# A change to a kernel

A Trainium2 kernel in raw Bass. Each change is traced through the code before it is run; then its result is given, and at the end why.

## The inputs

From the reference program:

~~~python
kernel_name = 'mk_adj_preln_d4_adj_r2_39b4b2'
~~~

The reference program's inputs, by name, type and shape:

~~~text
x: float32 [2048, 256]
adj: float32 [2048, 2048]
L0_gnn_Wks: float32 [8, 256, 64]
L0_gnn_Wqs: float32 [8, 256, 64]
L0_gnn_Wvs: float32 [8, 256, 64]
L0_gnn_Wo: float32 [8, 64, 256]
L1_gnn_W: float32 [256, 256]
L1_gnn_b: float32 [256]
L2_gnn_W1: float32 [128, 256]
L2_gnn_b1: float32 [128]
L2_gnn_W2: float32 [256, 128]
L2_gnn_b2: float32 [256]
L3_gnn_W_node: float32 [256, 256]
L3_gnn_b_node: float32 [256]
L3_gnn_K: float32 [4, 256, 256]
L3_gnn_A_self: float32 [4, 256]
L3_gnn_A_neigh: float32 [4, 256]
~~~

## The kernel

This version passes the check below. Parts that the changes do not touch are left out, as marked.

~~~python
from contextlib import ExitStack
import concourse.bass as bass
from concourse import mybir
F32 = mybir.dt.float32
F32R = mybir.dt.float32r
BF16 = mybir.dt.bfloat16
U8 = mybir.dt.uint8
ALU = mybir.AluOpType
ACT = mybir.ActivationFunctionType
AX = mybir.AxisListType
P = 128
N = 2048
D = 256
HEADS = 8
HD = 64
PAIRS = HEADS // 2
TILES = N // P
DC = D // P
BANK = 512
QUARTERS = N // BANK
CHUNKS = HEADS * QUARTERS
GAT_HEADS = 4
DX = D + GAT_HEADS
# ... lines 24 to 29 left out
HUGE = 3.0e38
def ds(i, size):
    return bass.ds(i * size, size)
def wait(eng, sem, value):
    if isinstance(value, int) and value <= 0:
        return
    eng.wait_ge(sem, value)
def wait_apart(eng, sem, value, passed):
    wait(eng, sem, value)
    if not isinstance(value, int):
        eng.sem_inc(passed, 1)
def stack_queries(eng, q_hi, q_lo, q_stack, p, stacked):
    for half in range(2):
        src = slice(half * HD, (half + 1) * HD)
# ... lines 44 to 48 left out
def project_keys_values(nc, x, adj, q_hi, q_lo, q_stack, k_stack, v, w, ident, eps, mv, rstd, row_sum,
                        col_count, dram):
    with ExitStack() as ctx:
        def sb(name, shape, dt=F32):
            return ctx.enter_context(nc.sbuf_tensor(name, shape, dt))
        def sem(name):
            return ctx.enter_context(nc.semaphore(name))
# ... lines 56 to 60 left out
        xc = sb("a_xc", [P, 2, D])
        hT = sb("a_hT", [P, 2, DC, BANK])
        turn_ps = [ctx.enter_context(nc.psum_tensor(f"a_turn{i}", [P, BANK], F32)) for i in range(2)]
# ... lines 64 to 144 left out
                def statistics(t):
                    if t % TPC == 0:
                        dve.wait_ge(x_loaded[t // TPC], 16)
                    nc.vector.bn_stats(stats[:, t, :], x[:, t, :]).then_inc(ln_step, 1)
                    dve.wait_ge(ln_step, t + 1)
                    nc.vector.bn_aggr(mv[:, t, :], stats[:, t, :]).then_inc(stats_ready, 1)
# ... lines 151 to 190 left out
                def deviation(t):
                    act.wait_ge(stats_ready, t + 1)
                    nc.scalar.activation(std[:, t:t + 1], mv[:, t, 1:2], ACT.Sqrt, bias=eps[:, :])\
                        .then_inc(std_ready, 1)
# ... lines 195 to 227 left out
                def turn(t):
                    pe.wait_ge(centred, t + 1)
                    wait(pe, relu_done, t - 1)
                    for d in range(DC):
                        last = nc.tensor.transpose(turn_ps[t % 2][:, d * P:(d + 1) * P],
                                                   xc[:, t % 2, d * P:(d + 1) * P], ident["i"][:, :])
                    last.then_inc(turned, 1)
# ... lines 235 to 265 left out
def build_mask(nc, dve, adj, own, ident, mask_step, done):
    nc.vector.tensor_scalar(adj, adj, -MASK_VAL, MASK_VAL, ALU.mult, ALU.add).then_inc(mask_step, 1)
    dve.wait_ge(mask_step, done + 1)
    nc.vector.tensor_tensor(own, own, ident["not"][:, :], ALU.mult).then_inc(mask_step, 1)
# ... lines 270 to 276 stand in the diff
        def sem(name):
            return ctx.enter_context(nc.semaphore(name))
        def ps(name):
            return ctx.enter_context(nc.psum_tensor(name, [P, BANK], F32))
        probs = sb("probs", [P, 4, N])
        probs_T = sb("probs_T", [P, 2, 2, BANK])
        xc = sb("b_xc", [P, D])
# ... lines 284 to 293 left out
        T = [ps(f"turn{i}") for i in range(2)]
        O = [ps(f"heads{i}") for i in range(2)]
        M = ps("misc")
        adj_loaded = sem("adj_loaded")
# ... lines 298 to 303 stand in the diff
        x_turned = sem("b_x_turned")
        relu_done = sem("b_relu_done")
# ... lines 306 to 310 left out
        scores_read = sem("scores_read")
# ... lines 312 to 332 left out
        with nc.Block() as block:
            @block.sync
            def _(sp):
                adj_rows = dram["adj"].rearrange("(t p) n -> t p n", p=P)
                def body(t, s, has_prev, has_cur, has_next):
                    if has_next:
                        wait_apart(sp, scores_read, CHUNKS * t, sp_passed)
                        sp.dma_start(mask[:, 1 - s, :], adj_rows[ds(t + 1, 1), :, :].rearrange("a p n -> (a p) n"))\
                            .then_inc(adj_loaded, 16)
                        for p in range(PAIRS):
                            wait_apart(sp, q_split, t + 1, sp_passed)
# ... lines 344 to 349 stand in the diff
                    if has_next:
                        pool.wait_ge(adj_loaded, 16 * (t + 1))
                        wait(pool, counted, t)
                        nc.gpsimd.tensor_tensor(col_count[:, :], mask[:, 1 - s, :], col_count[:, :], ALU.add)\
# ... lines 354 to 357 left out
            def _(dve):
# ... lines 359 to 369 left out
                def mask_scores(t, s, pair, j):
                    half, c = divmod(j, QUARTERS)
# ... lines 372 to 479 left out
            def _(pe):
# ... lines 481 to 533 left out
                def body(t, s, has_prev, has_cur, has_next):
                    for pair in range(PAIRS):
# ... lines 536 to 538 left out
                        for k in range(QUARTERS):
# ... lines 540 to 566 left out
                            if k == 0 and pair == 2 and has_next:
                                wait(pe, x_added, t)
                                pe.wait_ge(inv_copied, g - 1)
                                turn_x(t + 1)
                            if k == 2 and pair == 2 and has_next:
# ... lines 572 to 578 stand in the diff
        def sem(name):
# ... lines 580 to 586 stand in the diff
        xc = sb("c_xc", [P, 2, D])
        hT = sb("c_hT", [P, 2, DC, P])
        y = sb("y", [P, 2, DX])
        yr = sb("yr", [P, D])
        stats = sb("c_stats", [P, 6])
        mv = sb("c_mv", [P, 2, 2])
# ... lines 593 to 602 stand in the diff
        ones_b = sb("ones_b", [P, 1], BF16)
        in_deg_inv = sb("in_deg_inv", [P, TILES])
        r = sb("r", [P, TILES])
        r_any = sb("r_any", [P, TILES])
        scores = sb("gat_scores", [P, TILES, GAT_HEADS])
# ... lines 608 to 610 left out
        y_sum = sb("y_sum", [P, D])
        all_sum_T = sb("all_sum_T", [P, DC, P])
        all_k = sb("all_k", [P, GAT_HEADS, D])
        u = sb("u", [P, 2, D])
        acc = sb("acc", [P, 2, D])
        w2a = sb("w2a", [P, D])
        w2b = sb("w2b", [P, DC, P])
        w2b_T = sb("w2b_T", [P, D])
# ... lines 619 to 625 stand in the diff
        sum_ps = [ps("sum0"), ps("sum1")]
# ... lines 627 to 636 stand in the diff
        prep_act = sem("prep_act")
        ln_step = sem("c_ln_step")
# ... lines 639 to 641 left out
        deg_ready = sem("deg_ready")
        deg_root = sem("deg_root")
        x_step = sem("x_step")
# ... lines 645 to 647 left out
        dense_ready = sem("dense_ready")
        y_step = sem("y_step")
# ... lines 650 to 657 stand in the diff
        gat_exp = sem("gat_exp")
        z_ready = sem("z_ready")
        z_step = sem("z_step")
# ... lines 661 to 668 stand in the diff
            return ap.rearrange("p a d -> p (a d)")
        def over_ticks(eng, tick, first=2, lead=0):
            def peeled(t):
                tick(t, t % 2, lambda lag: 0 <= t - lag < TILES)
            for t in range(first):
                peeled(t)
            with eng.Fori(first // 2, TILES // 2 - lead) as i:
                for s in range(2):
                    tick(2 * i + s, s, lambda lag: True)
            for t in range(TILES - 2 * lead, TILES + 2):
                peeled(t)
        with nc.Block() as block:
            @block.sync
            def _(sp):
# ... lines 683 to 717 stand in the diff
                    sp.dma_start(out_rows[ds(t, 1), :, :].rearrange("a p d -> (a p) d"), acc[:, s, :])\
                        .then_inc(out_stored[s], 16)
                with sp.Fori(0, TILES // 2) as i:
                    for s in range(2):
                        store(2 * i + s, s)
                for s in range(2):
                    wait_apart(sp, out_stored[s], 16 * TILES // 2, sp_passed)
            @block.gpsimd
            def _(pool):
                nc.gpsimd.memset(ones[:, :], 1.0).then_inc(prep_pool, 1)
# ... lines 728 to 733 stand in the diff
                    nc.gpsimd.tensor_tensor(y_sum[:, :], y[:, s, 0:D], y_sum[:, :], ALU.add)\
                        .then_inc(y_summed, 1)
# ... lines 736 to 741 left out
            def _(dve):
                def statistics(n, t, s):
                    nc.vector.bn_stats(stats[:, :], one(x[:, ds(t, 1), :])).then_inc(ln_step, 1)
                    wait_apart(dve, ln_step, n + 1, dve_passed)
                    nc.vector.bn_aggr(mv[:, s, :], stats[:, :]).then_inc(stats_ready, 1)
                def center(n, t, s):
                    own = one(x[:, ds(t, 1), :])
                    dve.wait_ge(std_ready, n + 1)
                    nc.vector.reciprocal(rstd[:, s:s + 1], std[:, s:s + 1]).then_inc(rstd_ready, 1)
                    dve.wait_ge(rstd_ready, n + 1)
                    wait(dve, x_turned, n - 1)
                    nc.vector.tensor_scalar(xc[:, s, :], own, mv[:, s, 0:1], rstd[:, s:s + 1],
                                            ALU.subtract, ALU.mult).then_inc(centred, 1)
                def finish_y(layer, t, s):
                    n = (layer - 1) * TILES + t
                    width = DX if layer == 3 else D
# ... lines 758 to 765 stand in the diff
                            .then_inc(y_step, 1)
                        full = yr[:, :]
                    elif layer == 3:
                        nc.vector.tensor_copy(one(scores[:, ds(t, 1), :]), y[:, s, D:DX]).then_inc(y_step, 1)
# ... lines 770 to 773 left out
                    dve.wait_ge(y_step, YS * n + 2)
                    to = parts[layer % 2]
                    hi = to[:, ds(t, 1), 0, :].rearrange("p a d -> p (a d)")
                    lo = to[:, ds(t, 1), 1, :].rearrange("p a d -> p (a d)")
                    nc.vector.tensor_copy(hi, full).then_inc(y_step, 1)
# ... lines 779 to 829 stand in the diff
                        if live(0):
                            scale = in_deg_inv if layer == 1 else r
                            own = one(x[:, ds(t, 1), :])
                            dve.wait_ge(sums_ready, n + 1)
                            nc.vector.scalar_tensor_tensor(out=own, in0=sum_ps[s][:, 0:D], scalar=scale[:, ds(t, 1)],
                                                           in1=own, op0=ALU.mult, op1=ALU.add).then_inc(x_step, 1)
# ... lines 836 to 875 left out
                def out_tick(t, s, live):
                    if live(0):
                        n = 2 * TILES + t
                        dve.wait_ge(sums_ready, n + 1)
                        wait(dve, x_turned, n + TILES - 1)
                        nc.vector.tensor_copy(u[:, s, :], sum_ps[s][:, 0:D]).then_inc(x_step, 1)
# ... lines 882 to 887 stand in the diff
                        if isinstance(o, int):
                            wait(dve, out_stored[s], 16 * (o // 2))
# ... lines 890 to 892 left out
                        for h in range(GAT_HEADS):
                            src = all_k[:, h, :]
# ... lines 895 to 913 left out
            def _(act):
# ... lines 915 to 923 left out
                def deviation(n, s):
                    act.wait_ge(stats_ready, n + 1)
                    nc.scalar.activation(std[:, s:s + 1], mv[:, s, 1:2], ACT.Sqrt, bias=eps[:, :])\
                        .then_inc(std_ready, 1)
                def widen(n, t, s):
# ... lines 929 to 989 stand in the diff
                    pe.wait_ge(centred, n + 1) if src is xc else pe.wait_ge(x_step, XS * (n - TILES) + 2)
                    wait(pe, h_ready, n)
                    for d in range(DC):
                        last = nc.tensor.transpose(turn_ps[0][:, d * P:(d + 1) * P],
                                                   src[:, s, d * P:(d + 1) * P], ident["i"][:, :])
                    last.then_inc(x_turned, 1)
                def dense(layer, n, s):
                    pe.wait_ge(h_ready, n + 1)
                    wait(pe, y_step, YS * (n - 2) + 1)
                    weights, width = ((w1, D), (w2, D), (w3, DX))[layer - 1]
                    for d in range(DC):
# ... lines 1001 to 1106 stand in the diff
                        o = t - 2
                        pe.wait_ge(h_ready, n - 2 + TILES + 1)
                        wait(pe, z_step, 2 * GAT_HEADS * (o - 1))
# ... lines 1110 to 1116 left out
def build(nc, dram, out):
    with ExitStack() as ctx:
        def sb(name, shape, dt=F32):
            return ctx.enter_context(nc.sbuf_tensor(name, shape, dt))
        x = sb("x", [P, TILES, D])
        ident = {name: sb("ident_" + name, [P, P]) for name in ("i", "not", "bias")}
# ... lines 1123 to 1128 stand in the diff
            w = {"q": heads.enter_context(nc.sbuf_tensor("wq", [P, DC, HEADS * HD], F32)),
# ... lines 1130 to 1143 stand in the diff
def kernel(**inputs):
    import numpy as _np
# ... lines 1146 to 1149 left out
    arrays, dram = {}, {}
    for name in _INS:
        a = _np.ascontiguousarray(inputs[name])
        arrays[f"in_{name}_dram"] = a
        dram[name] = nc.dram_tensor(f"in_{name}_dram", a.shape, _mybir.dt.from_np(a.dtype),
# ... lines 1155 to 1159 left out
~~~

## The check

Each version is built for the chip and then run in the instruction-level simulator with its race detector on. The run must end, and the outputs must be finite and agree with the reference within bounds. A version can fail by a data race, a semaphore race, a deadlock, NaN or inf, wrong values, a read of memory that it has not written, or a refusal by the build. The simulator fills memory that was never written with NaN and refuses most reads of bytes that still belong to an earlier tile.

## Change 1, to the kernel above

~~~diff
--- before.py
+++ after.py
@@ -270,7 +270,8 @@
     dve.wait_ge(mask_step, done + 2)
     nc.vector.tensor_tensor(own, own, ident["bias"][:, :], ALU.add).then_inc(mask_step, 1)
     dve.wait_ge(mask_step, done + 3)
-def attend(nc, x, mask, q_hi, q_lo, q_stack, k_stack, v, w, ident, mv, rstd, row_sum, col_count, dram):
+def attend(nc, x, mask, q_hi, q_lo, q_stack, k_stack, v, w, ident, mv, rstd, row_sum, col_count,
+           w1, bias1, dram):
     with ExitStack() as ctx:
         def sb(name, shape, dt=F32):
             return ctx.enter_context(nc.sbuf_tensor(name, shape, dt))
@@ -298,6 +299,7 @@
         sp_passed = sem("b_sp_passed")
         dve_passed = sem("b_dve_passed")
         mask_step = sem("mask_step")
+        next_loaded = sem("next_loaded")
         counted = sem("counted")
         rows_summed = sem("rows_summed")
         centred = sem("b_centred")
@@ -344,6 +346,14 @@
                             wait_apart(sp, scores_ready, CHUNKS * t + 2 * QUARTERS * (p + 1), sp_passed)
                             stack_queries(sp, q_hi, q_lo, q_stack, p, q_stacked[p])
                 over_tiles(sp, body)
+                sp.dma_start(w1[:, :, :], dram["L1_gnn_W"].rearrange("(c p) o -> p c o", p=P))\
+                    .then_inc(next_loaded, 16)
+                sp.dma_start(bias1[:, :], dram["L1_gnn_b"].rearrange("(a n) -> a n", a=1).broadcast_to([P, D]))\
+                    .then_inc(next_loaded, 16)
+                for n in range(2):
+                    sp.wait_ge(scores_read, CHUNKS * (TILES - 1 + n))
+                    sp.dma_start(mask[:, n, :], adj_rows[n, :, :]).then_inc(next_loaded, 16)
+                sp.wait_ge(next_loaded, 16 * 4)
             @block.gpsimd
             def _(pool):
                 def body(t, s, has_prev, has_cur, has_next):
@@ -572,7 +582,7 @@
                                 pe.wait_ge(inv_copied, g)
                                 project_queries(t + 1)
                 over_tiles(pe, body)
-def graph_layers(nc, x, ident, eps, row_sum, col_count, dram, out):
+def graph_layers(nc, x, adj, ident, eps, row_sum, col_count, w1, bias1, dram, out):
     with ExitStack() as ctx:
         def sb(name, shape, dt=F32):
             return ctx.enter_context(nc.sbuf_tensor(name, shape, dt))
@@ -580,7 +590,6 @@
             return ctx.enter_context(nc.semaphore(name))
         def ps(name):
             return ctx.enter_context(nc.psum_tensor(name, [P, BANK], F32))
-        adj = sb("adj_in", [P, 2, N])
         adj_T = sb("adj_T", [P, TILES, N], U8)
         block_T = sb("block_T", [P, 2, N], F32R)
         parts = [sb(f"parts{i}", [P, TILES, 2, D], F32R) for i in range(2)]
@@ -593,10 +602,9 @@
         std = sb("c_std", [P, 2])
         rstd = sb("c_rstd", [P, 2])
         deg1 = sb("deg1", [P, TILES])
-        w1 = sb("w1", [P, DC, D])
         w2 = sb("w2", [P, DC, D])
         w3 = sb("w3", [P, DC, DX])
-        bias = sb("bias", [P, 3, DX])
+        bias = sb("bias", [P, 2, DX])
         gat_k = sb("gat_k", [P, DC, GAT_HEADS, D])
         ones = sb("ones", [P, P])
         ident_r = sb("ident_r", [P, P], F32R)
@@ -619,7 +627,7 @@
         wn_T = sb("wn_T", [P, DC, D])
         a_bc = sb("a_bc", [P, 2, GAT_HEADS, D])
         va = sb("va", [P, DC, GAT_HEADS])
-        va_junk = sb("va_junk", [P, D])
+        k_a = [all_k[:, :, :], a_bc[:, 1, :, :]]
         b_col = sb("b_col", [P, 1 + DC])
         b_bc = sb("b_bc", [P, 1 + DC, P])
         turn_ps = [ps("c_turn0"), ps("c_turn1")]
@@ -627,10 +635,12 @@
         small_ps = ps("small")
         dense_ps = [ps("dense0"), ps("dense1")]
         z_ps = [[dense_ps[0], dense_ps[1]], [turn_ps[1], ps("z3")]]
-        loaded = sem("weights_loaded")
+        adj_banks = [sum_ps[0], sum_ps[1], turn_ps[1], z_ps[1][1]]
+        w2_loaded = sem("w2_loaded")
+        w3_loaded = sem("w3_loaded")
         sp_passed = sem("c_sp_passed")
         dve_passed = sem("c_dve_passed")
-        adj_in = [sem("adj_in0"), sem("adj_in1")]
+        adj_in = [[sem(f"adj_in{s}_half{half}") for half in range(2)] for s in range(2)]
         prep_pool = sem("prep_pool")
         prep_dve = sem("prep_dve")
         prep_pe = sem("prep_pe")
@@ -650,8 +660,7 @@
         y_split = sem("y_split")
         y_summed = sem("y_summed")
         adj_turned = sem("adj_turned")
-        adj_kept_even = sem("adj_kept_even")
-        adj_kept_odd = sem("adj_kept_odd")
+        adj_kept = sem("adj_kept")
         block_ready = sem("block_ready")
         sums_ready = sem("sums_ready")
         gat_step = sem("gat_step")
@@ -661,8 +670,8 @@
         out_ready = sem("tile_out_ready")
         out_stored = [sem("out_stored0"), sem("out_stored1")]
         QB = BANK // P
-        LOADS = 14
-        VECTORS = 3 + 1 + DC * GAT_HEADS + 1 + DC
+        W2_LOADS = 5
+        W3_LOADS = 2 * DC + 3
         YS = 3
         XS = 2
         def one(ap):
@@ -683,35 +692,36 @@
                 adj_rows = dram["adj"].rearrange("(t p) n -> t p n", p=P)
                 def flat_bc(ap, n):
                     return ap.rearrange("(a n) -> a n", a=1).broadcast_to([P, n])
-                def load_adj(t, s):
-                    sp.dma_start(adj[:, s, :], adj_rows[ds(t, 1), :, :].rearrange("a p n -> (a p) n"))\
-                        .then_inc(adj_in[s], 16)
-                sp.dma_start(w1[:, :, :], dram["L1_gnn_W"].rearrange("(c p) o -> p c o", p=P)).then_inc(loaded, 16)
-                sp.dma_start(bias[:, 0, 0:D], flat_bc(dram["L1_gnn_b"], D)).then_inc(loaded, 16)
-                load_adj(0, 0)
-                load_adj(1, 1)
-                sp.dma_start(w2a[:, :], dram["L2_gnn_W1"]).then_inc(loaded, 16)
-                sp.dma_start(w2b[:, :, :], dram["L2_gnn_W2"].rearrange("(c p) m -> p c m", p=P)).then_inc(loaded, 16)
-                sp.dma_start(bias[:, 1, 0:D], flat_bc(dram["L2_gnn_b2"], D)).then_inc(loaded, 16)
-                sp.dma_start(w3[:, :, 0:D], dram["L3_gnn_W_node"].rearrange("(c p) o -> p c o", p=P)).then_inc(loaded, 16)
-                sp.dma_start(bias[:, 2, 0:D], flat_bc(dram["L3_gnn_b_node"], D)).then_inc(loaded, 16)
+                def next_adj(t, s):
+                    for half in range(2):
+                        cols = slice(half * N // 2, (half + 1) * N // 2)
+                        wait_apart(sp, adj_turned, QUARTERS * (t - 2) + 2 * (half + 1), sp_passed)
+                        sp.dma_start(adj[:, s, cols], adj_rows[ds(t, 1), :, cols].rearrange("a p n -> (a p) n"))\
+                            .then_inc(adj_in[s][half], 16)
+                sp.dma_start(w2b[:, :, :], dram["L2_gnn_W2"].rearrange("(c p) m -> p c m", p=P))\
+                    .then_inc(w2_loaded, 16)
+                sp.dma_start(w2a[:, :], dram["L2_gnn_W1"]).then_inc(w2_loaded, 16)
+                sp.dma_start(b_col[:, 0:1], dram["L2_gnn_b1"].rearrange("(p a) -> p a", a=1)).then_inc(w2_loaded, 16)
+                sp.dma_start(bias[:, 0, 0:D], flat_bc(dram["L2_gnn_b2"], D)).then_inc(w2_loaded, 16)
+                sp.dma_start(w3[:, :, 0:D], dram["L3_gnn_W_node"].rearrange("(c p) o -> p c o", p=P))\
+                    .then_inc(w2_loaded, 16)
+                next_adj(2, 0)
                 for c in range(DC):
                     sp.dma_start(gat_k[:, c, :, :],
                                  dram["L3_gnn_K"][:, c * P:(c + 1) * P, :].rearrange("h p f -> p h f"))\
-                        .then_inc(loaded, 16)
+                        .then_inc(w3_loaded, 16)
+                next_adj(3, 1)
                 for i, name in enumerate(("L3_gnn_A_self", "L3_gnn_A_neigh")):
                     sp.dma_start(a_bc[:, i, :, :].rearrange("p h f -> p (h f)"),
-                                 flat_bc(dram[name].rearrange("h f -> (h f)"), GAT_HEADS * D)).then_inc(loaded, 16)
-                sp.dma_start(b_col[:, 0:1], dram["L2_gnn_b1"].rearrange("(p a) -> p a", a=1)).then_inc(loaded, 16)
+                                 flat_bc(dram[name].rearrange("h f -> (h f)"), GAT_HEADS * D)).then_inc(w3_loaded, 16)
                 for c in range(DC):
                     sp.dma_start(b_col[:, 1 + c:2 + c],
                                  dram["L3_gnn_b_node"][c * P:(c + 1) * P].rearrange("(p a) -> p a", a=1))\
-                        .then_inc(loaded, 16)
-                with sp.Fori(1, TILES // 2) as i:
+                        .then_inc(w3_loaded, 16)
+                sp.dma_start(bias[:, 1, 0:D], flat_bc(dram["L3_gnn_b_node"], D)).then_inc(w3_loaded, 16)
+                with sp.Fori(2, TILES // 2) as i:
                     for s in range(2):
-                        t = 2 * i + s
-                        wait_apart(sp, adj_turned, QUARTERS * (t - 1), sp_passed)
-                        load_adj(t, s)
+                        next_adj(2 * i + s, s)
                 out_rows = out.rearrange("(t p) d -> t p d", p=P)
                 def store(t, s):
                     wait_apart(sp, out_ready, t + 1, sp_passed)
@@ -728,6 +738,21 @@
                 nc.gpsimd.memset(ones_b[:, :], 1.0).then_inc(prep_pool, 1)
                 nc.gpsimd.memset(y_sum[:, :], 0.0).then_inc(prep_pool, 1)
                 pool.wait_ge(prep_pool, 3)
+                pool.wait_ge(w2_loaded, 16 * W2_LOADS)
+                nc.gpsimd.tensor_tensor(b_bc[:, 0, :], ones[:, :], b_col[:, 0:1].to_broadcast([P, P]), ALU.mult)\
+                    .then_inc(prep_pool, 1)
+                pool.wait_ge(w3_loaded, 16 * W3_LOADS)
+                nc.gpsimd.tensor_tensor(a_bc[:, 0, :, :], a_bc[:, 0, :, :], a_bc[:, 1, :, :], ALU.add)\
+                    .then_inc(prep_pool, 1)
+                pool.wait_ge(prep_pool, 5)
+                for c in range(DC):
+                    nc.gpsimd.tensor_tensor(k_a[c], gat_k[:, c, :, :], a_bc[:, 0, :, :], ALU.mult)\
+                        .then_inc(prep_pool, 1)
+                for c in range(DC):
+                    nc.gpsimd.tensor_tensor(b_bc[:, 1 + c, :], ones[:, :],
+                                            b_col[:, 1 + c:2 + c].to_broadcast([P, P]), ALU.mult)\
+                        .then_inc(prep_pool, 1)
+                pool.wait_ge(prep_pool, 5 + 2 * DC)
                 def add_y(t, s):
                     pool.wait_ge(y_step, YS * (2 * TILES + t) + 1)
                     wait(pool, y_summed, t)
@@ -758,8 +783,8 @@
                     dve.wait_ge(dense_ready, n + 1)
                     if layer == 3:
                         wait(dve, y_summed, t - 1)
-                    nc.vector.tensor_tensor(y[:, s, 0:width], dense_ps[s][:, 0:width], bias[:, layer - 1, 0:width],
-                                            ALU.add).then_inc(y_step, 1)
+                    nc.vector.tensor_tensor(y[:, s, 0:width], dense_ps[s][:, 0:width],
+                                            bias1[:, :] if layer == 1 else bias[:, layer - 2, 0:width], ALU.add).then_inc(y_step, 1)
                     dve.wait_ge(y_step, YS * n + 1)
                     if layer == 2:
                         nc.vector.tensor_scalar(yr[:, :], y[:, s, 0:D], r[:, ds(t, 1)], None, ALU.mult)\
@@ -779,51 +804,40 @@
                     dve.wait_ge(y_step, YS * n + 3)
                     nc.vector.tensor_tensor(lo, full, hi.bitcast(F32), ALU.subtract).then_inc(y_split, 1)
                 nc.vector.tensor_copy(ident_r[:, :], ident["i"][:, :]).then_inc(prep_dve, 1)
-                dve.wait_ge(loaded, 16 * LOADS)
                 dve.wait_ge(prep_pe, 1)
                 nc.vector.reciprocal(in_deg_inv[:, :], small_ps[:, 0:TILES]).then_inc(prep_dve, 1)
+                nc.vector.tensor_scalar(deg1[:, :], row_sum[:, :], 1.0, 1.0 / HUGE, ALU.add, ALU.max)\
+                    .then_inc(deg_ready, 1)
                 def first_tick(t, s, live):
                     if live(0):
-                        statistics(t, t, s)
-                        for q in range(2):
-                            n = QUARTERS * t + 2 * q + 1
-                            dve.wait_ge(adj_turned, n + 1)
-                            nc.vector.tensor_copy(adj_T[:, ds(t, 1), (2 * q + 1) * BANK:(2 * q + 2) * BANK]
-                                                  .rearrange("p a n -> p (a n)"), sum_ps[1][:, :])\
-                                .then_inc(adj_kept_odd, 1)
+                        center(t, t, s)
+                    if live(-1):
+                        statistics(t + 1, t + 1, 1 - s)
                     if live(2):
                         finish_y(1, t - 2, s)
-                    if live(0):
-                        center(t, t, s)
-                over_ticks(dve, first_tick, first=4)
-                dve.wait_ge(prep_pool, 3)
-                nc.vector.tensor_scalar(deg1[:, :], row_sum[:, :], 1.0, 1.0 / HUGE, ALU.add, ALU.max)\
-                    .then_inc(deg_ready, 1)
-                dve.wait_ge(deg_root, 1)
-                nc.vector.reciprocal(deg1[:, :], r_any[:, :]).then_inc(deg_ready, 1)
-                dve.wait_ge(deg_ready, 2)
-                nc.vector.scalar_tensor_tensor(out=r[:, :], in0=row_sum[:, :], scalar=-1.0, in1=deg1[:, :],
-                                               op0=ALU.is_gt, op1=ALU.mult).then_inc(prep_dve, 1)
-                dve.wait_ge(prep_dve, 3)
-                at = 3
-                nc.vector.tensor_tensor(a_bc[:, 0, :, :], a_bc[:, 0, :, :], a_bc[:, 1, :, :], ALU.add)\
-                    .then_inc(prep_dve, 1)
-                dve.wait_ge(prep_dve, at + 1)
-                for c in range(DC):
-                    for h in range(GAT_HEADS):
-                        nc.vector.tensor_tensor_reduce(va_junk[:, :], gat_k[:, c, h, :], a_bc[:, 0, h, :],
-                                                       1.0, 0.0, ALU.mult, ALU.add, va[:, c, h:h + 1])\
+                    if not isinstance(t, int):
+                        return
+                    if t == 0:
+                        dve.wait_ge(deg_root, 1)
+                        nc.vector.reciprocal(deg1[:, :], r_any[:, :]).then_inc(deg_ready, 1)
+                        dve.wait_ge(deg_ready, 2)
+                        nc.vector.scalar_tensor_tensor(out=r[:, :], in0=row_sum[:, :], scalar=-1.0, in1=deg1[:, :],
+                                                       op0=ALU.is_gt, op1=ALU.mult).then_inc(prep_dve, 1)
+                    if t == 3:
+                        dve.wait_ge(prep_pe, 3)
+                        nc.vector.tensor_tensor(bias[:, 0, 0:D], small_ps[:, D:2 * D], bias[:, 0, 0:D], ALU.add)\
                             .then_inc(prep_dve, 1)
-                        dve.wait_ge(prep_dve, at + 2 + c * GAT_HEADS + h)
-                for i in range(1 + DC):
-                    nc.vector.tensor_scalar(b_bc[:, i, :], ones[:, :], b_col[:, i:i + 1], None, ALU.mult)\
-                        .then_inc(prep_dve, 1)
-                dve.wait_ge(prep_pe, 3)
-                nc.vector.tensor_tensor(bias[:, 1, 0:D], small_ps[:, 0:D], bias[:, 1, 0:D], ALU.add)\
-                    .then_inc(prep_dve, 1)
+                    if t == 5:
+                        dve.wait_ge(prep_pool, 5 + DC)
+                        for c in range(DC):
+                            nc.vector.tensor_reduce(va[:, c, :], k_a[c], AX.X, ALU.add).then_inc(prep_dve, 1)
+                statistics(0, 0, 0)
+                over_ticks(dve, first_tick, first=6, lead=1)
                 dve.wait_ge(prep_pe, 6)
-                nc.vector.tensor_copy(bias[:, 2, D:DX], small_ps[:, 0:GAT_HEADS]).then_inc(prep_dve, 1)
-                dve.wait_ge(prep_dve, VECTORS + 2)
+                nc.vector.tensor_copy(bias[:, 1, D:DX], small_ps[:, 0:GAT_HEADS]).then_inc(prep_dve, 1)
+                nc.vector.tensor_copy(w3[:, :, D:DX], small_ps[:, 2 * GAT_HEADS:(2 + DC) * GAT_HEADS]
+                                      .rearrange("p (c h) -> p c h", c=DC)).then_inc(prep_dve, 1)
+                dve.wait_ge(prep_dve, 6 + DC)
                 def layer_tick(layer):
                     def tick(t, s, live):
                         n = (layer - 1) * TILES + t
@@ -882,6 +896,8 @@
                         dve.wait_ge(x_step, XS * n + 1)
                         nc.vector.tensor_tensor(u[:, s, :], sum_ps[s][:, D:2 * D], u[:, s, :], ALU.add)\
                             .then_inc(x_step, 1)
+                    if isinstance(t, int) and t == 2:
+                        dve.wait_ge(prep_act, 6)
                     if live(2):
                         o = t - 2
                         to = acc[:, s, :]
@@ -929,61 +945,71 @@
                     wait(act, sums_ready, n - 1)
                     nc.scalar.activation(block_T[:, s, :], one(adj_T[:, ds(t, 1), :]), ACT.Copy)\
                         .then_inc(block_ready, 1)
+                def keep(t, q):
+                    act.wait_ge(adj_turned, QUARTERS * t + q + 1)
+                    nc.scalar.activation(adj_T[:, ds(t, 1), q * BANK:(q + 1) * BANK].rearrange("p a n -> p (a n)"),
+                                         adj_banks[q][:, :], ACT.Copy).then_inc(adj_kept, 1)
                 def first_tick(t, s, live):
+                    if isinstance(t, int) and t == TILES:
+                        act.wait_ge(adj_kept, QUARTERS)
+                        widen(0, 0, 0)
                     if live(0):
-                        for q in range(2):
-                            n = QUARTERS * t + 2 * q
-                            act.wait_ge(adj_turned, n + 1)
-                            nc.scalar.activation(adj_T[:, ds(t, 1), 2 * q * BANK:(2 * q + 1) * BANK]
-                                                 .rearrange("p a n -> p (a n)"), sum_ps[0][:, :], ACT.Copy)\
-                                .then_inc(adj_kept_even, 1)
+                        keep(t, 0)
+                        keep(t, 1)
                     if live(1):
                         relu(t - 1, 1 - s)
+                    if live(-1):
+                        deviation(t + 1, 1 - s)
                     if live(0):
-                        deviation(t, s)
-                over_ticks(act, first_tick, first=4)
-                act.wait_ge(adj_kept_even, 2 * TILES)
-                act.wait_ge(adj_kept_odd, 2 * TILES)
-                act.wait_ge(deg_ready, 1)
-                nc.scalar.activation(r_any[:, :], deg1[:, :], ACT.Sqrt).then_inc(deg_root, 1)
-                act.wait_ge(prep_pe, 2)
-                nc.scalar.activation(w2b_T[:, :], turn_ps[1][:, 0:D], ACT.Copy).then_inc(prep_act, 1)
-                for d in range(DC):
-                    act.wait_ge(prep_pe, 4 + d)
-                    if d == 0:
-                        nc.scalar.activation(w2[:, :, :].rearrange("p c o -> p (c o)"), dense_ps[0][:, :], ACT.Copy)\
+                        keep(t, 2)
+                        keep(t, 3)
+                    if not isinstance(t, int):
+                        return
+                    if t == 0:
+                        act.wait_ge(deg_ready, 1)
+                        nc.scalar.activation(r_any[:, :], deg1[:, :], ACT.Sqrt).then_inc(deg_root, 1)
+                    if t == 2:
+                        act.wait_ge(prep_pe, 2)
+                        nc.scalar.activation(w2b_T[:, :], small_ps[:, 0:D], ACT.Copy).then_inc(prep_act, 1)
+                    if t == 4:
+                        act.wait_ge(prep_pe, 4)
+                        nc.scalar.activation(w2[:, :, :].rearrange("p c o -> p (c o)"), small_ps[:, :], ACT.Copy)\
                             .then_inc(prep_act, 1)
-                    nc.scalar.activation(wn_T[:, d, :], sum_ps[d][:, 0:D], ACT.Copy).then_inc(prep_act, 1)
-                act.wait_ge(prep_pe, 7)
-                nc.scalar.activation(w3[:, :, D:DX], dense_ps[1][:, 0:DC * GAT_HEADS]
-                                     .rearrange("p (c h) -> p c h", c=DC), ACT.Copy).then_inc(prep_act, 1)
+                    if t == 5:
+                        act.wait_ge(prep_pe, 5)
+                        nc.scalar.activation(wn_T[:, :, :].rearrange("p d o -> p (d o)"), small_ps[:, :], ACT.Copy)\
+                            .then_inc(prep_act, 1)
+                deviation(0, 0)
+                over_ticks(act, first_tick, first=6, lead=1)
                 def layer_tick(layer):
                     def tick(t, s, live):
                         n = (layer - 1) * TILES + t
                         if live(-1):
                             widen(n + 1, t + 1, 1 - s)
+                        elif live(0) and layer < 3:
+                            widen(n + 1, 0, 0)
                         if live(1):
                             relu(n - 1 + TILES, 1 - s, ACT.Relu if layer < 3 else ACT.Copy)
                         if live(0) and layer < 3:
                             deviation(n + TILES, s)
                     return tick
-                def run_layer(layer):
-                    widen((layer - 1) * TILES, 0, 0)
-                    over_ticks(act, layer_tick(layer), lead=1)
-                run_layer(1)
-                run_layer(2)
-                widen(2 * TILES, 0, 0)
+                over_ticks(act, layer_tick(1), lead=1)
+                over_ticks(act, layer_tick(2), lead=1)
                 act.wait_ge(gat_step, 6)
                 for i in (2, 3):
                     nc.scalar.activation(g_tmp[:, i, :, :], g_tmp[:, i, :, :], ACT.Exp).then_inc(gat_exp, 1)
-                act.wait_ge(prep_pe, 8)
-                nc.scalar.activation(all_sum_T[:, :, :], small_ps[:, 0:D].rearrange("p (c n) -> p c n", c=DC),
-                                     ACT.Copy).then_inc(prep_act, 1)
-                act.wait_ge(prep_pe, 9)
-                for i in range(2):
-                    nc.scalar.activation(all_k[:, 2 * i:2 * i + 2, :].rearrange("p h f -> p (h f)"),
-                                         dense_ps[i][:, :], ACT.Copy).then_inc(prep_act, 1)
-                over_ticks(act, layer_tick(3), first=4, lead=1)
+                def last_tick(t, s, live):
+                    layer_tick(3)(t, s, live)
+                    if isinstance(t, int) and t == 0:
+                        act.wait_ge(prep_pe, 7)
+                        nc.scalar.activation(all_sum_T[:, :, :], small_ps[:, 0:D].rearrange("p (c n) -> p c n", c=DC),
+                                             ACT.Copy).then_inc(prep_act, 1)
+                    if isinstance(t, int) and t == 1:
+                        act.wait_ge(prep_pe, 8)
+                        for i in range(2):
+                            nc.scalar.activation(all_k[:, 2 * i:2 * i + 2, :].rearrange("p h f -> p (h f)"),
+                                                 dense_ps[i][:, :], ACT.Copy).then_inc(prep_act, 1)
+                over_ticks(act, last_tick, first=4, lead=1)
             @block.tensor
             def _(pe):
                 def turn(n, s, src):
@@ -1001,106 +1027,144 @@
                         last = nc.tensor.matmul(dense_ps[s][:, 0:width], hT[:, s, d, :], weights[:, d, :],
                                                 start=(d == 0), stop=(d == DC - 1))
                     last.then_inc(dense_ready, 1)
-                def sums(layer, n, t, s):
-                    pe.wait_ge(block_ready, n + 1)
-                    wait(pe, x_step, XS * (n - 1))
+                def sums(layer, n, t, s, nodes=range(TILES)):
                     src = parts[layer % 2]
-                    if layer == 2:
-                        nc.tensor.matmul(sum_ps[s][:, :], ident_r[:, :], src[:, ds(t, 1), :, :],
-                                         start=True, stop=False)
-                    for j in range(TILES):
+                    if nodes[0] == 0:
+                        pe.wait_ge(block_ready, n + 1)
+                        wait(pe, x_step, XS * (n - 1))
+                        if layer == 2:
+                            nc.tensor.matmul(sum_ps[s][:, :], ident_r[:, :], src[:, ds(t, 1), :, :],
+                                             start=True, stop=False)
+                    for j in nodes:
                         last = nc.tensor.matmul(sum_ps[s][:, :], block_T[:, s, j * P:(j + 1) * P],
                                                 src[:, j, :, :], start=(j == 0 and layer != 2),
                                                 stop=(j == TILES - 1))
-                    last.then_inc(sums_ready, 1)
+                    if nodes[-1] == TILES - 1:
+                        last.then_inc(sums_ready, 1)
+                def finish_layer(layer, t, turn_last, make_dense):
+                    n = layer * TILES
+                    if t == TILES:
+                        pe.wait_ge(y_split, n + TILES - 2)
+                        sums(layer + 1, n, 0, 0, range(0, TILES // 2))
+                        turn_last()
+                        sums(layer + 1, n, 0, 0, range(TILES // 2, TILES - 2))
+                        make_dense()
+                    else:
+                        pe.wait_ge(y_split, n + TILES - 1)
+                        sums(layer + 1, n, 0, 0, range(TILES - 2, TILES - 1))
+                        make_dense()
+                        pe.wait_ge(y_split, n + TILES)
+                        sums(layer + 1, n, 0, 0, range(TILES - 1, TILES))
                 pe.wait_ge(prep_pool, 3)
                 for t in range(TILES):
                     last = nc.tensor.matmul(small_ps[:, t:t + 1], col_count[:, t * P:(t + 1) * P], ones_b[:, :],
                                             start=True, stop=True)
                 last.then_inc(prep_pe, 1)
-                pe.wait_ge(loaded, 16 * LOADS)
+                def turn_adj(t, s, q):
+                    wait(pe, adj_kept, QUARTERS * (t - 1) + q + 1)
+                    for b in range(QB):
+                        m = q * QB + b
+                        last = nc.tensor.transpose(adj_banks[q][:, b * P:(b + 1) * P],
+                                                   adj[:, s, m * P:(m + 1) * P], ident["i"][:, :])
+                    last.then_inc(adj_turned, 1)
                 def first_tick(t, s, live):
-                    if live(0):
-                        pe.wait_ge(adj_in[s], (t - s) * 8 + 16)
-                        for q in range(QUARTERS):
-                            if q % 2 == 0:
-                                wait(pe, adj_kept_even, 2 * t + q // 2)
-                            else:
-                                wait(pe, adj_kept_odd, 2 * t + q // 2)
-                            for b in range(QB):
-                                m = q * QB + b
-                                last = nc.tensor.transpose(sum_ps[q % 2][:, b * P:(b + 1) * P],
-                                                           adj[:, s, m * P:(m + 1) * P], ident["i"][:, :])
-                            last.then_inc(adj_turned, 1)
+                    if not live(0):
+                        finish_layer(0, t, lambda: turn(t - 1, 1 - s, xc), lambda: dense(1, t - 2, s))
+                        return
+                    came = (t - s) * 8
+                    if not isinstance(t, int) or t >= 2:
+                        pe.wait_ge(adj_in[s][0], came)
+                    turn_adj(t, s, 0)
+                    turn_adj(t, s, 1)
                     if live(1):
                         turn(t - 1, 1 - s, xc)
+                    if not isinstance(t, int) or t >= 2:
+                        pe.wait_ge(adj_in[s][1], came)
+                    turn_adj(t, s, 2)
                     if live(2):
                         dense(1, t - 2, s)
-                over_ticks(pe, first_tick, first=4)
-                pe.wait_ge(prep_dve, VECTORS)
-                pe.wait_ge(adj_kept_even, 2 * TILES)
-                pe.wait_ge(adj_kept_odd, 2 * TILES)
-                pe.wait_ge(y_split, TILES)
-                for c in range(DC):
-                    last = nc.tensor.transpose(turn_ps[1][:, c * P:(c + 1) * P], w2b[:, c, :], ident["i"][:, :])
-                last.then_inc(prep_pe, 1)
-                pe.wait_ge(prep_act, 1)
-                nc.tensor.matmul(small_ps[:, 0:D], b_bc[:, 0, :], w2b_T[:, :], start=True, stop=True)\
-                    .then_inc(prep_pe, 1)
-                for c in range(DC):
-                    nc.tensor.matmul(dense_ps[0][:, c * D:(c + 1) * D], w2a[:, c * P:(c + 1) * P], w2b_T[:, :],
-                                     start=True, stop=True)
-                for d in range(DC):
-                    for c in range(DC):
-                        last = nc.tensor.transpose(sum_ps[d][:, c * P:(c + 1) * P],
-                                                   w3[:, c, d * P:(d + 1) * P], ident["i"][:, :])
-                    last.then_inc(prep_pe, 1)
-                pe.wait_ge(prep_dve, VECTORS + 1)
-                for d in range(DC):
-                    last = nc.tensor.matmul(small_ps[:, 0:GAT_HEADS], b_bc[:, 1 + d, :], va[:, d, :],
-                                            start=(d == 0), stop=(d == DC - 1))
-                last.then_inc(prep_pe, 1)
-                pe.wait_ge(prep_act, 4)
-                for c in range(DC):
-                    for d in range(DC):
-                        last = nc.tensor.matmul(dense_ps[1][:, c * GAT_HEADS:(c + 1) * GAT_HEADS],
-                                                wn_T[:, d, c * P:(c + 1) * P], va[:, d, :],
-                                                start=(d == 0), stop=(d == DC - 1))
-                last.then_inc(prep_pe, 1)
-                pe.wait_ge(prep_act, 5)
-                pe.wait_ge(prep_dve, VECTORS + 2)
+                    turn_adj(t, s, 3)
+                    if isinstance(t, int):
+                        prepare(t)
+                def prepare(t):
+                    if t == 1:
+                        pe.wait_ge(w2_loaded, 16 * W2_LOADS)
+                        pe.wait_ge(prep_dve, 2)
+                        for c in range(DC):
+                            last = nc.tensor.transpose(small_ps[:, c * P:(c + 1) * P], w2b[:, c, :], ident["i"][:, :])
+                        last.then_inc(prep_pe, 1)
+                    if t == 2:
+                        pe.wait_ge(prep_pool, 4)
+                        pe.wait_ge(prep_act, 1)
+                        nc.tensor.matmul(small_ps[:, D:2 * D], b_bc[:, 0, :], w2b_T[:, :], start=True, stop=True)\
+                            .then_inc(prep_pe, 1)
+                    if t == 3:
+                        pe.wait_ge(prep_dve, 4)
+                        for c in range(DC):
+                            last = nc.tensor.matmul(small_ps[:, c * D:(c + 1) * D], w2a[:, c * P:(c + 1) * P],
+                                                    w2b_T[:, :], start=True, stop=True)
+                        last.then_inc(prep_pe, 1)
+                    if t == 4:
+                        pe.wait_ge(prep_act, 2)
+                        for d in range(DC):
+                            for c in range(DC):
+                                last = nc.tensor.transpose(small_ps[:, (d * DC + c) * P:(d * DC + c + 1) * P],
+                                                           w3[:, c, d * P:(d + 1) * P], ident["i"][:, :])
+                        last.then_inc(prep_pe, 1)
+                    if t == 5:
+                        pe.wait_ge(prep_dve, 4 + DC)
+                        pe.wait_ge(prep_pool, 5 + 2 * DC)
+                        pe.wait_ge(prep_act, 3)
+                        for d in range(DC):
+                            nc.tensor.matmul(small_ps[:, 0:GAT_HEADS], b_bc[:, 1 + d, :], va[:, d, :],
+                                             start=(d == 0), stop=(d == DC - 1))
+                        for c in range(DC):
+                            for d in range(DC):
+                                last = nc.tensor.matmul(small_ps[:, (2 + c) * GAT_HEADS:(3 + c) * GAT_HEADS],
+                                                        wn_T[:, d, c * P:(c + 1) * P], va[:, d, :],
+                                                        start=(d == 0), stop=(d == DC - 1))
+                        last.then_inc(prep_pe, 1)
+                over_ticks(pe, first_tick, first=6)
                 def layer_tick(layer):
                     def tick(t, s, live):
                         n = (layer - 1) * TILES + t
-                        if live(0):
+                        def turn_next():
+                            turn(n - 1 + TILES, 1 - s, xc)
+                        def make_dense():
+                            dense(layer + 1, n - 2 + TILES, s)
+                        if not live(0):
+                            finish_layer(layer, t, turn_next, make_dense)
+                            return
+                        if live(1):
                             sums(layer, n, t, s)
-                        if live(1):
-                            turn(n - 1 + TILES, 1 - s, xc)
+                            turn_next()
                         if live(2):
-                            dense(layer + 1, n - 2 + TILES, s)
+                            make_dense()
                     return tick
-                for layer in (1, 2):
-                    pe.wait_ge(y_split, layer * TILES)
-                    over_ticks(pe, layer_tick(layer))
-                pe.wait_ge(y_split, 3 * TILES)
-                pe.wait_ge(y_summed, TILES)
-                for c in range(DC):
-                    last = nc.tensor.matmul(small_ps[:, c * P:(c + 1) * P], y_sum[:, c * P:(c + 1) * P], ones[:, :],
-                                            start=True, stop=True)
-                last.then_inc(prep_pe, 1)
-                pe.wait_ge(prep_act, 6)
-                pe.wait_ge(y_step, YS * 3 * TILES)
-                for i in range(2):
-                    for c in range(DC):
-                        last = nc.tensor.matmul(dense_ps[i][:, :], all_sum_T[:, c, :],
-                                                gat_k[:, c, 2 * i:2 * i + 2, :],
-                                                start=(c == 0), stop=(c == DC - 1))
-                last.then_inc(prep_pe, 1)
-                pe.wait_ge(prep_act, 8)
+                over_ticks(pe, layer_tick(1))
+                pe.wait_ge(prep_dve, 6 + DC)
+                over_ticks(pe, layer_tick(2))
                 def out_tick(t, s, live):
                     n = 2 * TILES + t
-                    if live(0):
+                    if live(0) and live(1):
                         sums(3, n, t, s)
+                    if isinstance(t, int) and t == 0:
+                        pe.wait_ge(y_summed, TILES)
+                        for c in range(DC):
+                            last = nc.tensor.matmul(small_ps[:, c * P:(c + 1) * P], y_sum[:, c * P:(c + 1) * P],
+                                                    ones[:, :], start=True, stop=True)
+                        last.then_inc(prep_pe, 1)
+                    if isinstance(t, int) and t == 1:
+                        pe.wait_ge(prep_act, 4)
+                        pe.wait_ge(y_step, YS * 3 * TILES)
+                        for i in range(2):
+                            for c in range(DC):
+                                last = nc.tensor.matmul(dense_ps[i][:, :], all_sum_T[:, c, :],
+                                                        gat_k[:, c, 2 * i:2 * i + 2, :],
+                                                        start=(c == 0), stop=(c == DC - 1))
+                        last.then_inc(prep_pe, 1)
+                    if isinstance(t, int) and t == 2:
+                        pe.wait_ge(prep_act, 6)
                     if live(1):
                         turn(n - 1 + TILES, 1 - s, u)
                     if live(2):
@@ -1123,6 +1187,9 @@
         eps = sb("eps", [P, 1])
         col_count = sb("col_count", [P, N], BF16)
         row_sum = sb("row_sum", [P, TILES])
+        mask = sb("mask", [P, 2, N])
+        w1 = sb("w1", [P, DC, D])
+        bias1 = sb("bias1", [P, D])
         with ExitStack() as heads:
             k_stack = heads.enter_context(nc.sbuf_tensor("k_stack", [P, HEADS, N], F32R))
             v = heads.enter_context(nc.sbuf_tensor("v", [P, TILES, HEADS * HD], F32))
@@ -1130,14 +1197,14 @@
                  "o": heads.enter_context(nc.sbuf_tensor("wo", [P, PAIRS, D], F32))}
             mv = heads.enter_context(nc.sbuf_tensor("mean_var", [P, TILES, 2], F32))
             rstd = heads.enter_context(nc.sbuf_tensor("rstd", [P, TILES], F32))
-            mask = heads.enter_context(nc.sbuf_tensor("mask", [P, 2, N], F32))
             q_hi = heads.enter_context(nc.sbuf_tensor("q_hi", [P, PAIRS, P], F32R))
             q_lo = heads.enter_context(nc.sbuf_tensor("q_lo", [P, PAIRS, P], F32R))
             q_stack = heads.enter_context(nc.sbuf_tensor("q_stack", [P, HEADS, 2, P], F32R))
             project_keys_values(nc, x, mask, q_hi, q_lo, q_stack, k_stack, v, w, ident, eps, mv, rstd,
                                 row_sum, col_count, dram)
-            attend(nc, x, mask, q_hi, q_lo, q_stack, k_stack, v, w, ident, mv, rstd, row_sum, col_count, dram)
-        graph_layers(nc, x, ident, eps, row_sum, col_count, dram, out)
+            attend(nc, x, mask, q_hi, q_lo, q_stack, k_stack, v, w, ident, mv, rstd, row_sum, col_count,
+                   w1, bias1, dram)
+        graph_layers(nc, x, mask, ident, eps, row_sum, col_count, w1, bias1, dram, out)
 _INS = ["x", "adj", "L0_gnn_Wks", "L0_gnn_Wqs", "L0_gnn_Wvs", "L0_gnn_Wo", "L1_gnn_W", "L1_gnn_b",
         "L2_gnn_W1", "L2_gnn_b1", "L2_gnn_W2", "L2_gnn_b2", "L3_gnn_W_node", "L3_gnn_b_node",
         "L3_gnn_K", "L3_gnn_A_self", "L3_gnn_A_neigh"]
~~~

### Trace

1. The diff in order.
   - `attend` gains `w1`, `bias1`, a semaphore `next_loaded` and four closing DMAs on SP (`w1`, `bias1`, `mask` slots 0 and 1).
   - `graph_layers` takes `adj` (the old `mask`), `w1` and `bias1`. It drops `adj_in`, `w1`, one bias row and `va_junk`, and adds `k_a`, `adj_banks`, `w2_loaded`, `w3_loaded`, half-tile `adj_in[s][half]` and a single `adj_kept`.
   - SP: new load order and `next_adj`. Pool: b_bc, the a_bc sum and the k_a products.
   - DVE: `center` before `statistics(t + 1)`; preparation at t = 0, 3, 5.
   - ACT: all four `keep`s, preparation at t = 0, 2, 4, 5, early `widen`.
   - PE: four adj banks, `prepare(t)`, split `sums`, `finish_layer`, output preparation at t = 0, 1, 2.
   - `build`: `mask`, `w1` and `bias1` move outside `heads`.

2. Do the closing mask DMAs overwrite live data? Tile t+1 goes into slot 1-s after `scores_read >= CHUNKS * t`, so tile t-1 must be read first. The tail waits for 32*15 = 480 before slot 0 (tile 14) and 512 before slot 1 (tile 15), which is the same rule. The `mask_scores` body is left out; the printed thresholds agree. `next_loaded` gets four increments of 16 and is waited at 64, the full sum, so no partial completion can meet it.

3. Space. In `graph_layers` `mask` replaces `adj_in` at 16 KiB, w1 moves, and a bias row plus `va_junk` go, so it shrinks by about 1 KiB. In `attend` w1 and bias1 add 3 KiB. The printed parts are about 41 (outer), 116 (heads) and 41 (probs, probs_T, xc) KiB, near 198 against about 208. Lines 284 to 293 are left out, so the total cannot be formed.

4. PSUM: turn 2, sum 2, small 1, dense 2, z3 1 = 8 banks, each [128, 512] fp32. `adj_banks` are sum0, sum1, turn1 and z3. `turn` writes only `turn_ps[0]`, so its transposes never meet an adj bank.

5. adj loads. Tiles 0 and 1 are in `mask` already. `next_adj(2, 0)` waits for `adj_turned` 2 and 4; turns q0, q1 of tile 0 give 2, and q3 gives 4. PE at t = 2 waits `came = 16`, at t = 3 (3-1)*8 = 16, at t = 4 it is 32, at t = 15 it is 112 = 7 loads. Each half has its own semaphore, and the next load into it waits for a turn that followed PE's wait, so two loads never share a count in flight.

6. Bank reuse. PE waits `adj_kept >= 4(t-1)+q+1`; t = 0 gives at most 0 and is skipped; t = 1, q = 0 gives 1; t = 15, q = 3 gives 60. Only ACT increments it, in the order q0..q3, and ACT is strict FIFO per the Trainium skill (PSUM page). That count means exactly tile t-1, bank q.

7. Does the interleaving cycle? ACT tick t is keep 0, keep 1, relu(t-1), deviation(t+1), keep 2, keep 3. deviation(t+1) needs DVE `statistics(t + 1)`, which follows `center(t)`; center needs std of t (ACT tick t-1) and `x_turned` t-1, turn(t-2) in PE tick t-1. PE turn(t-1) needs `centred` t, from DVE tick t-1. Each dependency goes to an earlier tick or an earlier part of this one. No cycle.

8. `over_ticks` with first 6, lead 1: peeled 0..5, loop i = 3..6 (t = 6..13), peeled 14..17. At t = 15 `live(-1)` is 16 < 16, false, so tile 16 is never read. PE has lead 0: loop t = 6..15, peeled 16, 17. Does `statistics(t + 1)` overwrite `stats` or `mv` early? `center(t)` waits std of t, hence bn_aggr(t) is complete; mv slot 1-s was last used by tile t-1, whose deviation finished before `center(t - 1)`.

9. Preparation counts.
   - w2_loaded: w2b, w2a, b_col, bias, w3 = 5. w3_loaded: gat_k 2, a_bc 2, b_col 2, bias 1 = 7 = 2*DC+3.
   - prep_pool: memsets 3, b_bc0 4, a_bc 5, k_a 6 and 7, b_bc 8 and 9. DVE waits 7, PE 4 and 9.
   - prep_dve: ident_r 1, in_deg_inv 2, r 3, bias 4, va 5 and 6, then 7 and 8. Final wait 6+DC = 8.
   - prep_pe: degrees 1, t = 1..5 give 2..6, output 7 and 8. prep_act: w2b_T 1, w2 2, wn_T 3, all_sum_T 4, all_k 5 and 6.

10. Is `small_ps` overwritten while read? PE t = 1 waits prep_dve 2 (in_deg read). t = 2 waits prep_act 1. t = 3 waits prep_dve 4 (bias read). t = 4 waits prep_act 2, t = 5 prep_act 3. Output writes follow `prep_dve >= 8`. Every writer has its reader's wait. The two accumulating groups at t = 5 run one after another, so a later `start` clears bits of finished columns only, and the data stays. Columns 8..16 are what DVE copies into w3. wn_T flat index d*256+c*128 equals `(d * DC + c) * P`.

11. Pool operands are SBUF. `k_a[1]` overwrites `a_bc[:, 1]`, read by the sum; `pool.wait_ge(prep_pool, 5)` stands between. `all_k` as scratch is reduced by t = 5, long before ACT refills it. bias row 0 is DMA data under w2_loaded; DVE reaches it through prep_pe 3, after PE's wait for 80.

12. Could the waits in `prepare` block? PE t = 3 waits for DVE tick 3, which needs finish_y(1) (dense in PE tick 3, before prepare) and prep_pe 3. PE t = 5 waits ACT tick 5, whose keeps are turned already, and DVE tick 5, which needs w3 loads; SP issues those after `adj_turned` 8. All come earlier.

13. The removed `adj_kept_even/odd` waits protected `widen`. ACT now waits only 4 before widen(0). Who orders tile 7? keep(15, 3) waits `adj_turned` 64, which PE raised after seeing `adj_kept` 60, so tiles 0..14 are complete. Tile 15 is widened after `sums_ready` 14, whose PE chain began with `block_ready`, raised by ACT after keep(15, 3). Closed by those waits.

14. Does the early `sums(1, 0, ...)` hit sum0 before keep(15, 0) has read it? It waits `block_ready` 1; widen(0) is issued at ACT t = 16, behind keep(15, 3) in the FIFO. Closed.

15. `finish_layer(0, 16)`: y_split 14 covers nodes 0..13; at t = 17, 15 then 16 cover nodes 14 and 15. For layer 1: y_split 30, block_ready 17 from `widen(n + 1, 0, 0)` at t = 15, which waits `sums_ready` 15 (slot 0 last used by sums 14), and x_step 30, tile 14 done. Other banks are used between parts of the group, so sum0 keeps its bits. `sums` for t = 0 is skipped later by `live(1)`, and in `out_tick` by `live(0) and live(1)`; sums_ready rises once per tile. The last increment is on node 15.

16. Output: t = 0 all_sum needs y_summed 16; ACT t = 0 copies it (4); PE t = 1 waits 4 and y_step 144, so both dense banks are read; ACT t = 1 relu needs turn 48, which PE issues after those matmuls, then all_k gives 6. PE and DVE at t = 2 wait 6. No cycle.

17. Nothing found fails. The riskiest access is the early layer sum into sum0, closed by `pe.wait_ge(block_ready, n + 1)`. What remains open is space in `attend` and the lines left out. The forecast is a pass.

Verdict before the run: it passes the check (chance of passing: 80 in 100).

### Result

The version passed the check.

## Why change 1 passed

A near version failed with a semaphore race:

~~~text
SemaphoreRace: PE (I-6436) waits for semaphore $166 adj_in0 >= 16, which can be met by SP (I-4772) (incremented it to 16) and also by SP (I-4774) (incremented it to 32): on hardware the wait may pass after either.
~~~

From that version to this one:

~~~diff
--- before.py
+++ after.py
@@ -641,5 +641,5 @@
         sp_passed = sem("c_sp_passed")
         dve_passed = sem("c_dve_passed")
-        adj_in = [sem("adj_in0"), sem("adj_in1")]
+        adj_in = [[sem(f"adj_in{s}_half{half}") for half in range(2)] for s in range(2)]
         prep_pool = sem("prep_pool")
         prep_dve = sem("prep_dve")
@@ -698,5 +698,5 @@
                         wait_apart(sp, adj_turned, QUARTERS * (t - 2) + 2 * (half + 1), sp_passed)
                         sp.dma_start(adj[:, s, cols], adj_rows[ds(t, 1), :, cols].rearrange("a p n -> (a p) n"))\
-                            .then_inc(adj_in[s], 16)
+                            .then_inc(adj_in[s][half], 16)
                 sp.dma_start(w2b[:, :, :], dram["L2_gnn_W2"].rearrange("(c p) m -> p c m", p=P))\
                     .then_inc(w2_loaded, 16)
@@ -1072,7 +1072,7 @@
                         finish_layer(0, t, lambda: turn(t - 1, 1 - s, xc), lambda: dense(1, t - 2, s))
                         return
-                    came = (t - s) * 16 - 32
+                    came = (t - s) * 8
                     if not isinstance(t, int) or t >= 2:
-                        pe.wait_ge(adj_in[s], came + 16)
+                        pe.wait_ge(adj_in[s][0], came)
                     turn_adj(t, s, 0)
                     turn_adj(t, s, 1)
@@ -1080,5 +1080,5 @@
                         turn(t - 1, 1 - s, xc)
                     if not isinstance(t, int) or t >= 2:
-                        pe.wait_ge(adj_in[s], came + 32)
+                        pe.wait_ge(adj_in[s][1], came)
                     turn_adj(t, s, 2)
                     if live(2):
~~~

The half-tile loads are where it could most easily have broken. `next_adj` issues two DMAs per tile into one slot, and PE turns the first half before it needs the second. With one semaphore per slot, both DMAs add 16 to it. SP's wait for the second half, `QUARTERS * (t - 2) + 2 * (half + 1)`, is on turns of tile t-2, so it does not wait for the first DMA to land: for tile 2 the waits are 2 and 4, and both DMAs can be in flight. PE's wait for 16 on `adj_in0` could then be met by either, which is what the message says of SP (I-4772) and SP (I-4774).

This version gives each half its own semaphore: `.then_inc(adj_in[s][half], 16)`, with waits on `adj_in[s][0]` and `adj_in[s][1]` for `came = (t - s) * 8`, which is 16 at t = 2 and 32 at t = 4. The next increment of one such semaphore follows `adj_turned` for that half, and PE raises that only after its own wait.

The rule is in the message, and the DMA page of the Trainium skill agrees: two DMAs in flight on one semaphore can fill a count before the first has landed; use one semaphore per in-flight slot.

The trace in hindsight. Step 5 decided it: "Each half has its own semaphore", and a new load into a half follows PE's wait on the previous one. The near version's failure is the case that step excludes.

False: step 10 counts "two accumulating groups at t = 5". There are three: one into columns 0..4, and one for each of the two values of c, into columns 8..12 and 12..16. They still run one after another, so its conclusion stands. Step 12 is loose: SP issues the two `gat_k` loads after `adj_turned` 4, and only the other five w3 loads after 8; the order it argues is unchanged. Steps 13 and 14 stand: `wait(act, sums_ready, n - 1)` with n = 15 gives 14, and widen(0) is issued behind keep(15, 3).

Step 2 leaned on the left-out `mask_scores` body; step 3 could not form the total in `attend`. The pass settles both for the build and the simulator; a chip run is not run.

To carry over. When a load is split into pieces that can be in flight together and are waited for separately, check that each piece has its own semaphore and that its next increment follows the consumer's wait or the increments which that wait counted.
